# A change to a kernel

A Trainium2 kernel in raw Bass. Each change is traced through the code before it is run; then its result is given, and at the end why.

## The inputs

From the reference program:

~~~python
kernel_name = 'mk_decoder_preln_d1_seqx_r4_f2b62f'
~~~

The reference program's inputs, by name, type and shape:

~~~text
x: float32 [16, 128, 512]
ctx_2048: float32 [16, 128, 512]
mask_BxS2_ik0: int32 [16, 128]
L0_attn_time_maa_x: float32 [1, 1, 512]
L0_attn_time_maa_w: float32 [1, 1, 512]
L0_attn_time_maa_k: float32 [1, 1, 512]
L0_attn_time_maa_v: float32 [1, 1, 512]
L0_attn_time_maa_r: float32 [1, 1, 512]
L0_attn_time_maa_g: float32 [1, 1, 512]
L0_attn_time_maa_w1: float32 [512, 160]
L0_attn_time_maa_w2: float32 [5, 32, 512]
L0_attn_time_decay: float32 [1, 1, 512]
L0_attn_time_decay_w1: float32 [512, 64]
L0_attn_time_decay_w2: float32 [64, 512]
L0_attn_time_faaaa: float32 [8, 64]
L0_attn_W_r: float32 [512, 512]
L0_attn_W_k: float32 [512, 512]
L0_attn_W_v: float32 [512, 512]
L0_attn_W_g: float32 [512, 512]
L0_attn_W_o: float32 [512, 512]
L0_attn_ln_gamma: float32 [512]
L0_attn_ln_beta: float32 [512]
L0_xattn_Wq: float32 [512, 512]
L0_xattn_bq: float32 [512]
L0_xattn_Wk: float32 [512, 512]
L0_xattn_bk: float32 [512]
L0_xattn_Wv: float32 [512, 512]
L0_xattn_bv: float32 [512]
L0_xattn_Wo: float32 [512, 512]
L0_xattn_bo: float32 [512]
L0_xattn_ln_gamma: float32 [512]
L0_xattn_ln_beta: float32 [512]
L0_xattn_residual_scale: float32 []
L0_ffn_w1: float32 [2048, 512]
L0_ffn_b1: float32 [2048]
L0_ffn_w2: float32 [512, 2048]
L0_ffn_b2: float32 [512]
~~~

## The kernel

This version passes the check below. Parts that the changes do not touch are left out, as marked.

~~~python
from contextlib import ExitStack
import numpy as np
import concourse.bass as bass
from concourse import mybir
F32 = mybir.dt.float32
F32R = mybir.dt.float32r
BF16 = mybir.dt.bfloat16
I32 = mybir.dt.int32
I16 = mybir.dt.int16
ALU = mybir.AluOpType
ACT = mybir.ActivationFunctionType
AX_X = mybir.AxisListType.X
B, T, C = 16, 128, 512
P = 128
NC = C // P
# ... lines 16 to 21 stand in the diff
NF = FF // P
# ... lines 23 to 30 left out
def wide(ap, shape):
    return ap.to_broadcast(shape)
# ... lines 33 to 50 left out
def rwkv_phase(nc, a, x_out, persist):
    with ExitStack() as ctx:
        def sb(name, shape, dt=F32):
            return ctx.enter_context(nc.sbuf_tensor(name, shape, dt))
        semaphores = []
        def sem(name):
            semaphores.append(ctx.enter_context(nc.semaphore("r_" + name)))
# ... lines 58 to 68 stand in the diff
        gamma = sb("gamma", [P, NC])
        beta = sb("beta", [P, NC])
        vmean = sb("vmean", [P, NC * H])
        ident = sb("ident", [P, P])
# ... lines 73 to 75 left out
        xt = sb("xt", [P, 2, C])
# ... lines 77 to 83 stand in the diff
        stf = sb("stf", [P, 2, 6])
        mvf = sb("mvf", [P, 2, 2])
# ... lines 86 to 104 stand in the diff
        L = ctx.enter_context(nc.psum_tensor("L", [P, 2 * C], F32))
        wload = {n: sem(f"wload_{n}") for n in "krvgo"}
        wsplit_hi = sem("wsplit_hi")
        wsplit_lo = sem("wsplit_lo")
        cload = sem("cload")
        cload_late = sem("cload_late")
        setup = sem("setup")
        zeroed = sem("zeroed")
# ... lines 113 to 119 left out
        xnT_ready = sem("xnT_ready")
# ... lines 121 to 127 stand in the diff
        hi_ready = sem("hi_ready")
# ... lines 129 to 134 left out
        g_done, k_done, v_done, r_done = (sem(f"{n}_done") for n in "gkvr")
        g_tanh = sem("g_tanh")
        g_ready, k_ready, v_ready, r_ready = (sem(f"{n}_ready") for n in "gkvr")
        rk_ready = sem("rk_ready")
# ... lines 139 to 141 left out
        R_up = sem("R_up")
        K_up = sem("K_up")
        D_up = sem("D_up")
# ... lines 145 to 147 left out
        y_ready = sem("y_ready")
# ... lines 149 to 151 left out
        y_squared = sem("y_squared")
        y_sums = sem("y_sums")
# ... lines 154 to 157 left out
        z_gated = sem("z_gated")
        y_turned = sem("y_turned")
        zh_ready = sem("zh_ready")
        zl_ready = sem("zl_ready")
        o_done = sem("o_done")
        xr_in = sem("xr_in")
        x1_ready = sem("x1_ready")
        x1_out = sem("x1_out")
        wch_in = sem("wch_in")
        wch_used = sem("wch_used")
# ... lines 168 to 187 stand in the diff
            return t[:, :, :].rearrange("p k (b t) -> p (k b) t", b=2)
# ... lines 189 to 191 left out
        with nc.Block() as block:
            @block.sync
            def _(sp):
                sp.dma_start(xt[:, :, :], x_v[0]).then_inc(x_in, 16)
# ... lines 196 to 204 stand in the diff
                sp.dma_start(tdec[:, :], a["tdec"]).then_inc(cload_late, 16)
                sp.dma_start(masks[:, :, :], a["masks"]).then_inc(cload_late, 16)
# ... lines 207 to 235 stand in the diff
                for n in "kr":
                    pool.dma_start(chunks(stage[n]), weights_v[n]).then_inc(wload[n], 16)
                def up(r, i):
# ... lines 239 to 248 stand in the diff
                        for i in range(6):
# ... lines 250 to 252 left out
                        pool.tensor_tensor(PY[:, :, :].rearrange("p k t -> p (k t)").rearrange("p (g n) -> p g n", n=N),
                                           V[:, :, :].rearrange("p b (h n) -> p (b h) n", n=N),
# ... lines 255 to 267 stand in the diff
                pool.wait_ge(cload, 4 * 16)
                run(step)
            @block.scalar
            def _(act):
                def split_weight(n):
                    act.wait_ge(wload[n], 16)
# ... lines 274 to 283 stand in the diff
                    if p > 0:
                        act.wait_ge({"k": k_done, "v": v_done, "g": g_done, "r": r_done}[n], p)
# ... lines 286 to 289 left out
                def step(n, p, q, r):
# ... lines 291 to 297 left out
                    if f:
# ... lines 299 to 301 left out
                        else:
                            act.wait_ge(zeroed, 1)
                        act.activation(xn_now(), X1[:, :].rearrange("p (g t) -> p g t", t=T), ACT.Copy).then_inc(xnT_ready, 1)
# ... lines 305 to 345 stand in the diff
                            act.activation(D[:, 2 * T * k:2 * T * (k + 1)].rearrange("p (b t) -> p b t", b=2),
                                           X2[:, :].rearrange("p (b k t) -> p k b t", b=2, k=NC)[:, k, :, :], ACT.Exp,
# ... lines 348 to 359 left out
                    if t_:
                        act.wait_ge(z_gated, r + 1)
                        if s_:
                            act.wait_ge(r_done, q + 1)
                        elif r == PAIRS - 1:
# ... lines 365 to 371 stand in the diff
                            act.wait_ge(y_done, q)
                            act.wait_ge(bonus_v, q)
                        act.activation(V[:, :, :].rearrange("p b c -> p (b c)"), X0[:, :], ACT.Copy).then_inc(v_ready, 1)
                    if first:
# ... lines 376 to 382 stand in the diff
                            act.wait_ge(z_gated, q)
                        act.activation(S[:, :, :].rearrange("p k t -> p (k t)"), X0[:, :], ACT.Tanh, scale=0.5).then_inc(g_tanh, 1)
# ... lines 385 to 391 left out
            def _(pe):
# ... lines 393 to 405 stand in the diff
                    for k in range(NC):
# ... lines 407 to 416 left out
                    return mm
# ... lines 418 to 426 stand in the diff
                            pe.wait_ge(x1_ready, r)
                    elif i > 1 or r > 0:
                        pe.wait_ge(A_part, STEPS * r + i - 1)
                    ps = level_ps(i)
# ... lines 431 to 440 stand in the diff
                    if t_:
                        if r == 0:
# ... lines 443 to 449 stand in the diff
                                               start=True, stop=True)
                        mm.then_inc(bonus_done, 1)
                    if f:
                        pe.wait_ge(xn_ready, 2 * (p + 1))
# ... lines 454 to 460 stand in the diff
# ... lines 461 to 463 left out
                    if s_:
                        if q == 0:
                            pe.wait_ge(wsplit_lo, 1)
# ... lines 467 to 473 stand in the diff
                    if s_:
# ... lines 475 to 477 left out
                    if s_:
                        channel_major("k", X0, 2)
# ... lines 480 to 488 stand in the diff
                    if s_:
# ... lines 490 to 497 stand in the diff
# ... lines 498 to 510 left out
                    if t_:
                        level(r, 6)
                        pe.wait_ge(A_part, STEPS * (r + 1))
# ... lines 514 to 524 stand in the diff
# ... lines 525 to 536 left out
                        for k in range(NC):
                            for b in range(2):
                                rows = slice(D_DECAY * b, D_DECAY * b + D_DECAY)
# ... lines 540 to 542 left out
# ... lines 543 to 549 stand in the diff
                    if t_:
# ... lines 551 to 557 left out
                    if s_:
# ... lines 559 to 565 stand in the diff
                    if s_:
# ... lines 567 to 570 left out
                        for m in range(NC):
# ... lines 572 to 578 stand in the diff
                            pe.wait_ge(wsplit_lo, 5)
# ... lines 580 to 586 left out
            def _(dve):
# ... lines 588 to 609 left out
                def maa_x(p):
# ... lines 611 to 613 left out
# ... lines 614 to 620 stand in the diff
# ... lines 621 to 626 left out
                    else:
# ... lines 628 to 638 stand in the diff
                    dve.wait_ge(hi_ready, 4 * p + j)
                    xh, xl = half["wkvgr"[j]]
# ... lines 641 to 648 stand in the diff
# ... lines 649 to 651 left out
                    dve.wait_ge(level_done, STEPS * r + i + 1)
# ... lines 653 to 667 stand in the diff
                    accept(i)
                heads = [P, 2 * H, N]
                def by_head(t):
                    return t[:, :, :].rearrange("p b (h n) -> p (b h) n", n=N)
                def y_front(r):
# ... lines 673 to 683 stand in the diff
                    dve.wait_ge(y_rstd, r + 1)
                    dve.tensor_tensor(by_head(y), by_head(y), wide(sm[:, 2, :].unsqueeze(2), heads), ALU.mult).then_inc(y_scaled, 1)
# ... lines 686 to 692 stand in the diff
                    dve.tensor_reduce(vmean[:, :], per_head, AX_X, ALU.add).then_inc(v_sums, 1)
                    dve.wait_ge(v_sums, 1)
                    dve.tensor_scalar(vmean[:, :], vmean[:, :], 1.0 / N, None, ALU.mult).then_inc(v_means, 1)
# ... lines 696 to 702 stand in the diff
                    dve.tensor_scalar(gamma[:, :], gamma[:, :], 0.5, None, ALU.mult).then_inc(setup, 1)
                    dve.tensor_scalar(beta[:, :], beta[:, :], 0.5, None, ALU.mult).then_inc(setup, 1)
                def step(n, p, q, r):
                    first = p == 0
                    f, s_, t_ = p is not None, q is not None, r is not None
# ... lines 708 to 713 left out
                    if f:
                        maa_x(p)
                        if first:
# ... lines 717 to 728 stand in the diff
# ... lines 729 to 740 left out
                    if f:
                        mix(p, 2)
# ... lines 743 to 752 stand in the diff
# ... lines 753 to 767 left out
# ... lines 768 to 785 stand in the diff
    with ExitStack() as ctx:
        def sb(name, shape, dt=F32):
            return ctx.enter_context(nc.sbuf_tensor(name, shape, dt))
        semaphores = []
        def sem(name):
            semaphores.append(ctx.enter_context(nc.semaphore("c_" + name)))
            return semaphores[-1]
# ... lines 793 to 817 left out
        K = sb("Kx", [P, NC, 2 * T])
# ... lines 819 to 827 left out
        xr = sb("cxr", [P, 2, C])
        wch = sb("cwch", [P, FF])
# ... lines 830 to 832 left out
        S = ctx.enter_context(nc.psum_tensor("Sc", [P, 4, C], F32))
        wload = {n: sem(f"wload_{n}") for n in "qkvo"}
        wsplit_hi = sem("wsplit_hi")
        wsplit_lo = sem("wsplit_lo")
        cload = sem("cload")
        cload_late = sem("cload_late")
        setup = sem("setup")
        wsum_done = sem("wsum_done")
        x_in, ctx_in, xr_in, x2_out, wch_in = (sem(n) for n in ("x_in", "ctx_in", "xr_in", "x2_out", "wch_in"))
# ... lines 842 to 846 left out
        q_ready, k_ready = sem("q_ready"), sem("k_ready")
# ... lines 848 to 862 left out
        x_v = x_out.rearrange("(n b) t c -> n t b c", b=2)
        ctx_v = a["ctx"].rearrange("(n b) t c -> n t b c", b=2)
        weights_v = {n: a["X" + n].rearrange("(k p) c -> p k c", p=P) for n in "qkvo"}
        E_flat = E[:, :, :, :, :].rearrange("p b j k t -> p (b j k t)")
        stage = {"q": E_flat[:, 0:NC * C], "k": E_flat[:, NC * C:], "v": E_flat[:, 0:NC * C], "o": E_flat[:, NC * C:]}
# ... lines 868 to 870 left out
        def chunks(t):
            return t.rearrange("p (k c) -> p k c", k=NC)
# ... lines 873 to 1147 left out
                    dve.tensor_scalar(below[:, :], wch[:, :], persist["bounds"][:, bass.ds(p + PAIRS, 1)], None, ALU.is_lt).then_inc(below_ready, 1)
# ... lines 1149 to 1212 left out
                        dve.tensor_scalar(persist["bounds"][:, at:at + 4], wide(ws[:, w:w + 1], [P, 4]), 0.5 - side, None, ALU.mult).then_inc(setup, 1)
                run_pipeline(dve, step, PAIRS, 4)
        clear(nc, semaphores)
def ffn_phase(nc, a, x_out, persist):
    with ExitStack() as ctx:
        def sb(name, shape, dt=F32):
            return ctx.enter_context(nc.sbuf_tensor(name, shape, dt))
        def sem(name):
            return ctx.enter_context(nc.semaphore("f_" + name))
# ... lines 1222 to 1246 left out
        xr = [sb(f"fxr{n}", [P, C]) for n in range(2)]
# ... lines 1248 to 1256 left out
        cload, biases_in, b1_in, rows_in = (sem(n) for n in ("cload", "biases_in", "b1_in", "rows_in"))
        x_in = [sem(f"x_in{n}") for n in range(2)]
        xr_in = [sem(f"xr_in{n}") for n in range(2)]
        out_out = [sem(f"out_out{n}") for n in range(2)]
        s_ident, s_unit, s_zero, s_b1 = (sem(n) for n in ("ident", "unit", "zero", "b1"))
# ... lines 1262 to 1268 left out
        x_v = x_out
# ... lines 1270 to 1493 left out
def decoder_layer(nc, a, out):
# ... lines 1495 to 1501 stand in the diff
        ffn_phase(nc, a, out, persist)
def kernel(**inputs):
    import concourse.bacc as bacc
    from concourse.bass_utils import run_bass_kernel_spmd
    def attn(name):
        return np.asarray(inputs["L0_attn_" + name])
    def chunked(v):
        v = np.asarray(v).reshape(-1, NC, P)
        return np.ascontiguousarray(v.transpose(2, 0, 1))
# ... lines 1511 to 1515 left out
    w1, w2 = np.asarray(inputs["L0_ffn_w1"]), np.asarray(inputs["L0_ffn_w2"])
    arrays = {
# ... lines 1518 to 1521 left out
        "w1": attn("time_maa_w1"),
# ... lines 1523 to 1529 stand in the diff
        "wff": np.concatenate([w1.T.reshape(NC, P, FF),
# ... lines 1531 to 1553 left out
~~~

## The check

Each version is built for the chip and then run in the instruction-level simulator with its race detector on. The run must end, and the outputs must be finite and agree with the reference within bounds. A version can fail by a data race, a semaphore race, a deadlock, NaN or inf, wrong values, a read of memory that it has not written, or a refusal by the build. The simulator fills memory that was never written with NaN and refuses most reads of bytes that still belong to an earlier tile.

## Change 1, to the kernel above

~~~diff
--- before.py
+++ after.py
@@ -16,6 +16,7 @@
 PAIRS = B // 2
 H, N = 8, 64
 D_MIX, D_DECAY = 32, 64
+MIX_ROWS = 3 * D_MIX + 2
 LEVELS = [1, 2, 4, 8, 16, 32, 64]
 XH, XD = 16, 32
 FF = 2048
@@ -58,11 +59,10 @@
             return semaphores[-1]
         W = {n: (sb(f"W{n}h", [P, NC, C], F32R), sb(f"W{n}l", [P, NC, C], F32R)) for n in "rkvgo"}
         w1 = sb("w1", [P, NC, 5 * D_MIX])
-        w2a = sb("w2a", [4 * D_MIX, C])
-        w2b = sb("w2b", [D_MIX, C])
+        w2s = sb("w2s", [MIX_ROWS, 5, C], F32R)
         wd1 = sb("wd1", [P, NC, D_DECAY])
         wd2 = sb("wd2", [2 * D_DECAY, C])
-        maa = sb("maa", [P, 6, NC])
+        maa = sb("maa", [P, NC])
         tdec = sb("tdec", [P, NC])
         usel = sb("usel", [P, NC, 2])
         bonus = sb("bonus", [P, NC])
@@ -77,7 +77,9 @@
         xnT = sb("xnT", [P, NC, 2, T + 1])
         xx = sb("xx", [P, NC, 2 * T])
         a4 = sb("a4", [P, 2 * T])
-        a1 = sb("a1", [D_MIX, 2 * T])
+        ah = sb("ah", [P, 2 * T], F32R)
+        al = sb("al", [P, 2 * T], F32R)
+        stack = sb("stack", [MIX_ROWS, 5, 2 * T], F32R)
         aw = [sb(f"aw{s}", [2 * D_DECAY, T]) for s in range(2)]
         xf = [sb(f"xf{s}", [P, NC, 2 * T]) for s in range(2)]
         half = {n: (sb(f"x{n}h", [P, NC, 2 * T], F32R), sb(f"x{n}l", [P, NC, 2 * T], F32R)) for n in "kvgr"}
@@ -86,19 +88,16 @@
         vef = sb("vef", [P, 2])
         rsf = sb("rsf", [P, 2])
         S = sb("S", [P, NC, 2 * T])
-        z = sb("z", [P, NC, 2 * T])
-        R = sb("R", [P, 2 * NC, T])
-        K = [sb(f"K{s}", [P, NC * 2 * T]) for s in range(2)]
+        R = sb("R", [P, 2 * NC, 2, T])
+        K = sb("K", [P, 2, NC * 2 * T])
         V = sb("V", [P, 2, C])
-        D = sb("D", [P, 2 * NC * 2 * T])
+        D = sb("D", [P, 3 * NC * T])
         PY = sb("PY", [P, NC, 2 * T])
         dg = sb("dg", [P, 2 * H])
-        A = sb("A", [P, 2, 2, NC, T])
+        A = sb("A", [P, 2, NC, 2, T])
         y = sb("y", [P, 2, C])
-        ysq = sb("ysq", [P, 2, C])
         sm = sb("sm", [P, 3, 2 * H])
-        xr = sb("xr", [P, 2, C])
-        wch = sb("wch", [P, FF // 2])
+        wch = sb("wch", [P, FF // 4])
         X0 = ctx.enter_context(nc.psum_tensor("X0", [P, 2 * C], F32))
         X1 = ctx.enter_context(nc.psum_tensor("X1", [P, 2 * C], F32))
         X2 = ctx.enter_context(nc.psum_tensor("X2", [P, 2 * C], F32))
@@ -121,7 +120,15 @@
         xx_ready = sem("xx_ready")
         xxx_ready = sem("xxx_ready")
         a_done = sem("a_done")
-        a_ready = sem("a_ready")
+        a_tanh = sem("a_tanh")
+        a_hi = sem("a_hi")
+        a_lo = sem("a_lo")
+        stacked = sem("stacked")
+        g_stacked = sem("g_stacked")
+        w2_in = sem("w2_in")
+        w2_hi, w2_lo = sem("w2_hi"), sem("w2_lo")
+        w2_stacked = sem("w2_stacked")
+        ones_ready = sem("ones_ready")
         m_done = sem("m_done")
         mix_ready = sem("mix_ready")
         xf_ready = sem("xf_ready")
@@ -168,20 +175,29 @@
         x_v = a["x"].rearrange("(n b) t c -> n t b c", b=2)
         o_v = x_out.rearrange("(n b) t c -> n t b c", b=2)
         weights_v = {n: a["W" + n].rearrange("(k p) c -> p k c", p=P) for n in "kgvro"}
-        A_flat = A[:, :, :, :, :].rearrange("p a b k t -> p (a b k t)")
-        stage = {"k": A_flat, "r": D[:, :], "v": A_flat, "g": D[:, :], "o": A_flat}
+        A_flat = A[:, :, :, :, :].rearrange("p b k a t -> p (b k a t)")
+        K_flat = K[:, :, :].rearrange("p s n -> p (s n)")
+        ysq = PY[:, :, :].rearrange("p k t -> p (k t)").rearrange("p (b c) -> p b c", b=2)
+        z = y[:, :, :].rearrange("p b c -> p (b c)").rearrange("p (k t) -> p k t", k=NC)
+        w2_pieces = ((PY[:, :, :].rearrange("p k t -> p (k t)"), half["v"][0], half["r"][0], 0, 2),
+                     (y[:, :, :].rearrange("p b c -> p (b c)"), half["v"][1], half["r"][1], 2, 4),
+                     (S[:, :, :].rearrange("p k t -> p (k t)"), half["g"][0], half["g"][1], 4, 5))
+        stage = {"k": A_flat, "r": K_flat, "v": A_flat, "g": K_flat, "o": A_flat}
         split_order = "krvgo"
         STEPS = len(LEVELS)
         def chunks(t):
             return t.rearrange("p (k c) -> p k c", k=NC)
-        D_at = [sum(2 * NC * T >> j for j in range(i)) for i in range(STEPS)]
+        def D_all(i):
+            at = 2 * NC * T * (i % 2)
+            return D[:, at:at + (2 * NC * T >> i)]
         def level_D(i, side):
-            n = 2 * NC * T >> i
-            return D[:, D_at[i]:D_at[i] + n].rearrange("p (n two) -> p n two", two=2)[:, :, side]
+            return D_all(i).rearrange("p (n two) -> p n two", two=2)[:, :, side]
+        def R_head(par):
+            return R[N * par:N * par + N, :, par, :]
         def tokens(t, i, side):
             return t.rearrange("p (n two m) -> p n two m", two=2, m=LEVELS[i])[:, :, side, :]
         def level_ps(i):
-            return (L, X2)[i % 2][:, :].rearrange("p (a b k t) -> p a b k t", a=2, b=2, k=NC)
+            return (L, X2)[i % 2][:, :].rearrange("p (b k a t) -> p b k a t", a=2, b=2, k=NC)
         def xn_now():
             return xnT[:, :, :, 1:T + 1].rearrange("p k b t -> p (k b) t")
         def eights(t):
@@ -196,9 +212,12 @@
                 sp.dma_start(ident[:, :], a["ident"]).then_inc(cload, 16)
                 sp.dma_start(mhalf[:, :], a["mhalf"]).then_inc(cload, 16)
                 sp.dma_start(w1[:, :, :], a["w1"].rearrange("(k p) f -> p k f", p=P)).then_inc(cload, 16)
-                sp.dma_start(maa[:, :, :], a["maa"]).then_inc(cload, 16)
-                sp.dma_start(w2a[:, :], a["w2"][0:4 * D_MIX, :]).then_inc(cload_late, 16)
-                sp.dma_start(w2b[:, :], a["w2"][4 * D_MIX:5 * D_MIX, :]).then_inc(cload_late, 16)
+                sp.dma_start(maa[:, :], a["maa"]).then_inc(cload, 16)
+                for raw, _, _, j0, j1 in w2_pieces:
+                    piece = raw[0:D_MIX, 0:C * (j1 - j0)].rearrange("d (j c) -> d j c", c=C)
+                    sp.dma_start(piece, a["w2"].rearrange("(j d) c -> d j c", d=D_MIX)[:, j0:j1, :]).then_inc(w2_in, 16)
+                    sp.dma_start(raw[D_MIX:D_MIX + 1, 0:C * (j1 - j0)].rearrange("d (j c) -> d j c", c=C),
+                                 a["maar"].rearrange("(d j) c -> d j c", d=1)[:, j0:j1, :]).then_inc(w2_in, 16)
                 sp.dma_start(wd1[:, :, :], a["wd1"].rearrange("(k p) f -> p k f", p=P)).then_inc(cload_late, 16)
                 sp.dma_start(wd2[0:D_DECAY, :], a["wd2"]).then_inc(cload_late, 16)
                 sp.dma_start(wd2[D_DECAY:2 * D_DECAY, :], a["wd2"]).then_inc(cload_late, 16)
@@ -207,29 +226,36 @@
                 sp.dma_start(gamma[:, :], a["gamma"]).then_inc(cload_late, 16)
                 sp.dma_start(beta[:, :], a["beta"]).then_inc(cload_late, 16)
                 sp.dma_start(bonus[:, :], a["u"]).then_inc(cload_late, 16)
+                def load_part(p, part):
+                    if p > 0 or part > 0:
+                        sp.wait_ge(wch_used, 4 * p + part)
+                    sp.dma_start(wch[:, :], a["wff"][p, :, FF // 4 * part:FF // 4 * (part + 1)]).then_inc(wch_in, 16)
                 def step(n, p, q, r):
-                    if r is not None:
-                        if r > 0:
-                            sp.wait_ge(x1_ready, r)
-                            sp.dma_start(o_v[r - 1], xr[:, :, :]).then_inc(x1_out, 16)
-                            sp.wait_ge(x1_out, 16 * r)
-                        sp.dma_start(xr[:, :, :], x_v[r]).then_inc(xr_in, 16)
+                    if r is not None and r > 0:
+                        sp.wait_ge(x1_ready, r)
+                        sp.dma_start(o_v[r - 1], y[:, :, :]).then_inc(x1_out, 16)
                     if n is not None and n > 0:
                         sp.wait_ge(xn_turned, n)
                         sp.dma_start(xt[:, :, :], x_v[n]).then_inc(x_in, 16)
+                    if p == 0:
+                        for i, w in enumerate("vg"):
+                            sp.wait_ge(wsplit_lo, i + 1)
+                            sp.dma_start(chunks(stage[w]), weights_v[w]).then_inc(wload[w], 16)
                     if p is not None:
-                        if p > 0:
-                            sp.wait_ge(wch_used, 2 * p)
-                        sp.dma_start(wch[:, :], a["wff"][p, :, 0:FF // 2]).then_inc(wch_in, 16)
+                        load_part(p, 0)
+                        load_part(p, 1)
                         if p == 0:
-                            for i, w in enumerate("vgo"):
-                                sp.wait_ge(wsplit_lo, i + 1)
-                                sp.dma_start(chunks(stage[w]), weights_v[w]).then_inc(wload[w], 16)
-                        sp.wait_ge(wch_used, 2 * p + 1)
-                        sp.dma_start(wch[:, :], a["wff"][p, :, FF // 2:]).then_inc(wch_in, 16)
+                            sp.wait_ge(wsplit_lo, 3)
+                            sp.dma_start(chunks(stage["o"]), weights_v["o"]).then_inc(wload["o"], 16)
+                        load_part(p, 2)
+                    if r is not None:
+                        sp.wait_ge(zl_ready, r + 1)
+                        sp.dma_start(y[:, :, :], x_v[r]).then_inc(xr_in, 16)
+                    if p is not None:
+                        load_part(p, 3)
                 run(step)
                 sp.wait_ge(x1_ready, PAIRS)
-                sp.dma_start(o_v[PAIRS - 1], xr[:, :, :]).then_inc(x1_out, 16)
+                sp.dma_start(o_v[PAIRS - 1], y[:, :, :]).then_inc(x1_out, 16)
                 sp.wait_ge(x1_out, 16 * PAIRS)
             @block.gpsimd
             def _(pool):
@@ -239,10 +265,11 @@
                     pool.wait_ge(level_done, STEPS * r + i + 1)
                     if i == 0:
                         pool.wait_ge(decay_ready, r + 1)
+                        pool.wait_ge(rk_ready, r + 1)
                     else:
                         pool.wait_ge(D_up, 5 * r + i)
                         pool.wait_ge(K_up, 6 * r + i)
-                    left = tokens(K[r % 2][:, :], i, 0)
+                    left = tokens(K[:, r % 2, :], i, 0)
                     pool.tensor_tensor(left, left, wide(level_D(i, 1).unsqueeze(2), left.shape), ALU.mult).then_inc(K_up, 1)
                 def step(n, p, q, r):
                     if r is not None:
@@ -255,13 +282,16 @@
                                            wide(dg[:, :].unsqueeze(2), [P, 2 * H, N]), ALU.mult).then_inc(bonus_v, 1)
                         pool.wait_ge(y_var, r + 1)
                         pool.tensor_tensor(sm[:, 2, :], sm[:, 1, :], mhalf[:, 0:2 * H], ALU.pow).then_inc(y_rstd, 1)
-                    if q is not None:
-                        pool.wait_ge(k_ready, q + 1)
-                        pool.wait_ge(r_ready, q + 1)
-                        if q > 0:
-                            pool.wait_ge(y_ready, q)
-                        pool.tensor_tensor(PY[:, :, :].rearrange("p k t -> p (k t)"), R[:, :, :].rearrange("p g t -> p (g t)"),
-                                           K[q % 2][:, :], ALU.mult).then_inc(rk_ready, 1)
+                    if p == 0:
+                        pool.wait_ge(w2_hi, 3)
+                        pool.wait_ge(w2_lo, 3)
+                        for _, high, low, j0, j1 in w2_pieces:
+                            for at, src in ((0, high), (D_MIX, high), (2 * D_MIX, low)):
+                                pool.dma_start(w2s[at:at + D_MIX, j0:j1, :].rearrange("d j c -> d (j c)"),
+                                             src[0:D_MIX, :, :].rearrange("d k t -> d (k t)")[:, 0:C * (j1 - j0)]).then_inc(w2_stacked, 16)
+                            for at, src in ((3 * D_MIX, high), (3 * D_MIX + 1, low)):
+                                pool.dma_start(w2s[at:at + 1, j0:j1, :].rearrange("d j c -> d (j c)"),
+                                             src[D_MIX:D_MIX + 1, :, :].rearrange("d k t -> d (k t)")[:, 0:C * (j1 - j0)]).then_inc(w2_stacked, 16)
                     if n is not None:
                         pool.wait_ge(var_eps, n + 1)
                         pool.tensor_tensor(rsf[:, :], vef[:, :], mhalf[:, 0:2], ALU.pow).then_inc(rstd, 1)
@@ -274,10 +304,33 @@
                     if n == "v":
                         act.wait_ge(v_centered, 1)
                     act.activation(W[n][0][:, :, :], chunks(stage[n]), ACT.Copy).then_inc(wsplit_hi, 1)
-                def abs_sum(p, half_chunk):
-                    act.wait_ge(wch_in, 32 * p + 16 * (half_chunk + 1))
-                    act.activation(wch[:, :], wch[:, :], ACT.Abs,
-                                   accum_out=persist["abs_sum"][:, p * 2 + half_chunk:p * 2 + half_chunk + 1]).then_inc(wch_used, 1)
+                def abs_sum(p, part):
+                    act.wait_ge(wch_in, 64 * p + 16 * (part + 1))
+                    at = 4 * p + part
+                    act.activation(wch[:, :], wch[:, :], ACT.Abs, accum_out=persist["abs_sum"][:, at:at + 1]).then_inc(wch_used, 1)
+                def stack_rows(j, at, src):
+                    act.activation(stack[at:at + D_MIX, j, :], src[D_MIX * j:D_MIX * j + D_MIX, :], ACT.Copy).then_inc(stacked, 1)
+                def stack_inputs(p):
+                    act.wait_ge(a_done, p + 1)
+                    if p > 0:
+                        act.wait_ge(m_done, 5 * p)
+                        act.wait_ge(g_stacked, 3 * p)
+                    act.activation(a4[:, :], X1[:, 0:2 * T], ACT.Tanh).then_inc(a_tanh, 1)
+                    act.wait_ge(a_tanh, 2 * p + 1)
+                    act.activation(ah[:, :], a4[:, :], ACT.Copy).then_inc(a_hi, 1)
+                    stack_rows(0, 0, a4)
+                    stack_rows(0, 2 * D_MIX, a4)
+                    act.wait_ge(a_lo, p + 1)
+                    stack_rows(0, D_MIX, al.bitcast(F32))
+                    for j in range(1, 4):
+                        stack_rows(j, 0, a4)
+                        stack_rows(j, 2 * D_MIX, a4)
+                        stack_rows(j, D_MIX, al.bitcast(F32))
+                    act.wait_ge(stacked, 12 * (p + 1))
+                    act.activation(a4[0:D_MIX, :], X1[0:D_MIX, C:C + 2 * T], ACT.Tanh).then_inc(a_tanh, 1)
+                    act.wait_ge(a_tanh, 2 * (p + 1))
+                    for at in (0, 2 * D_MIX):
+                        act.activation(stack[at:at + D_MIX, 4, :], a4[0:D_MIX, :], ACT.Copy).then_inc(g_stacked, 1)
                 def hi(p, j):
                     n = "wkvgr"[j]
                     act.wait_ge(xf_ready, 5 * p + j + 1)
@@ -305,41 +358,45 @@
                         if first:
                             split_weight("k")
                             split_weight("r")
+                            for i, (raw, high, _, j0, j1) in enumerate(w2_pieces):
+                                act.wait_ge(w2_in, 6 * 16)
+                                act.activation(high[0:D_MIX + 1, :, :].rearrange("d k t -> d (k t)")[:, 0:C * (j1 - j0)],
+                                               raw[0:D_MIX + 1, 0:C * (j1 - j0)], ACT.Copy).then_inc(w2_hi, 1)
                     if s_:
                         act.wait_ge(k_done, q + 1)
-                        if q > 1:
+                        if q == 0:
+                            act.wait_ge(wsplit_lo, 4)
+                        elif q > 1:
                             act.wait_ge(level_done, STEPS * (q - 1))
-                            act.wait_ge(rk_ready, q - 1)
-                        act.activation(K[q % 2][:, :], X0[:, :], ACT.Copy).then_inc(k_ready, 1)
-                    if f:
-                        act.wait_ge(a_done, p + 1)
-                        if p > 0:
-                            act.wait_ge(m_done, 5 * p)
-                        act.activation(a4[:, :], X1[:, 0:2 * T], ACT.Tanh).then_inc(a_ready, 1)
-                        act.activation(a1[:, :], X1[0:D_MIX, C:C + 2 * T], ACT.Tanh).then_inc(a_ready, 1)
+                        act.activation(K[:, q % 2, :], X0[:, :], ACT.Copy).then_inc(k_ready, 1)
+                    if f:
+                        stack_inputs(p)
                         act.wait_ge(wd1_done, p + 1)
                         if p > 1:
                             act.wait_ge(wd2_done, p - 1)
                         act.activation(aw[p % 2][:, :], X1[:, 0:T], ACT.Tanh).then_inc(aw_ready, 1)
                         hi(p, 1)
                         abs_sum(p, 0)
+                        abs_sum(p, 1)
                     if t_:
                         act.wait_ge(y_ready, r + 1)
-                        act.activation(ysq[:, :, :], y[:, :, :], ACT.Square).then_inc(y_squared, 1)
+                        act.activation(ysq, y[:, :, :], ACT.Square).then_inc(y_squared, 1)
                     if first:
                         split_weight("v")
                     if s_:
                         act.wait_ge(r_done, q + 1)
                         if q > 0:
                             act.wait_ge(level_done, STEPS * q)
-                            act.wait_ge(rk_ready, q)
-                        act.activation(R[:, :, :].rearrange("p g t -> p (g t)"), X1[:, :], ACT.Copy).then_inc(r_ready, 1)
+                        else:
+                            act.wait_ge(zeroed, 2)
+                        for par in range(2):
+                            act.activation(R_head(par), X1[N * par:N * par + N, :].rearrange("p (g t) -> p g t", t=T), ACT.Copy).then_inc(r_ready, 1)
                         act.wait_ge(wd2_done, q + 1)
                         if q == 0:
                             act.wait_ge(wsplit_lo, 4)
-                            act.wait_ge(cload_late, 10 * 16)
+                            act.wait_ge(cload_late, 8 * 16)
                         else:
-                            act.wait_ge(R_up, 6 * q)
+                            act.wait_ge(R_up, 12 * q)
                             act.wait_ge(K_up, 6 * q)
                             act.wait_ge(D_up, 5 * q)
                         for k in range(NC):
@@ -365,7 +422,7 @@
                             act.wait_ge(r_done, PAIRS)
                         if r > 0:
                             act.wait_ge(o_done, r)
-                        act.activation(half["r"][0][:, :, :], z[:, :, :], ACT.Copy).then_inc(zh_ready, 1)
+                        act.activation(half["r"][0][:, :, :], z, ACT.Copy).then_inc(zh_ready, 1)
                     if s_:
                         act.wait_ge(v_done, q + 1)
                         if q > 0:
@@ -376,7 +433,8 @@
                         split_weight("g")
                     if f:
                         hi(p, 2)
-                        abs_sum(p, 1)
+                        abs_sum(p, 2)
+                        abs_sum(p, 3)
                     if s_:
                         act.wait_ge(g_done, q + 1)
                         if q > 0:
@@ -393,13 +451,18 @@
                 def turn(out, in_):
                     return pe.transpose(out, in_, ident[:, :])
                 def mix(p, j, ps):
+                    if j == 0:
+                        if p == 0:
+                            pe.wait_ge(w2_stacked, 15 * 16)
+                            pe.wait_ge(ones_ready, 1)
+                        pe.wait_ge(stacked, 12 * p + 3)
+                    elif j == 1:
+                        pe.wait_ge(stacked, 12 * (p + 1))
+                    elif j == 3:
+                        pe.wait_ge(g_stacked, 3 * (p + 1))
+                    at = (0, 1, 2, 4, 3)[j]
                     for k in range(NC):
-                        if j == 3:
-                            w, x = w2b[:, P * k:P * k + P], a1[:, :]
-                        else:
-                            at = D_MIX * min(j, 3)
-                            w, x = w2a[at:at + D_MIX, P * k:P * k + P], a4[at:at + D_MIX, :]
-                        mm = pe.matmul(ps[:, 2 * T * k:2 * T * (k + 1)], w, x, start=True, stop=True)
+                        mm = pe.matmul(ps[:, 2 * T * k:2 * T * (k + 1)], w2s[:, at, P * k:P * k + P], stack[:, at, :], start=True, stop=True)
                     mm.then_inc(m_done, 1)
                 def channel_major(n, ps, m):
                     xh, xl = half[n]
@@ -418,9 +481,9 @@
                 def level(r, i):
                     if i == 0:
                         pe.wait_ge(k_ready, r + 1)
-                        pe.wait_ge(r_ready, r + 1)
+                        pe.wait_ge(r_ready, 2 * (r + 1))
                     else:
-                        pe.wait_ge(R_up, 6 * r + i)
+                        pe.wait_ge(R_up, 12 * r + 2 * i)
                         pe.wait_ge(K_up, 6 * r + i)
                     if i == 1:
                         if r > 0:
@@ -431,10 +494,8 @@
                     for b in range(2):
                         for k in range(NC):
                             g = 2 * k + b
-                            for par in range(2):
-                                rows = slice(N * par, N * par + N)
-                                mm = pe.matmul(ps[:, par, b, k, :], K[r % 2][rows, T * g:T * g + T], tokens(R[rows, g, :], i, 1),
-                                               start=True, stop=True)
+                            mm = pe.matmul(ps[:, b, k, :, :].rearrange("p a t -> p (a t)"), K[:, r % 2, T * g:T * g + T],
+                                           tokens(R[:, g, :, :].rearrange("p a t -> p (a t)"), i, 1), start=True, stop=True)
                     mm.then_inc(level_done, 1)
                 def step(n, p, q, r):
                     f, s_, t_ = p is not None, q is not None, r is not None
@@ -443,7 +504,7 @@
                             pe.wait_ge(setup, 5)
                         pe.wait_ge(rk_ready, r + 1)
                         if r + 1 < PAIRS:
-                            pe.wait_ge(mix_ready, 5 * NC * (r + 2))
+                            pe.wait_ge(mix_ready, 5 * (r + 2))
                         for b in range(2):
                             for k in range(NC):
                                 mm = pe.matmul(X1[:, H * b + 2 * k:H * b + 2 * k + 2], PY[:, k, T * b:T * b + T], usel[:, k, :],
@@ -454,7 +515,7 @@
                         if t_:
                             pe.wait_ge(bonus_ready, r + 1)
                         elif p > 0:
-                            pe.wait_ge(mix_ready, 5 * NC * p)
+                            pe.wait_ge(mix_ready, 5 * p)
                         for k in range(NC):
                             for b in range(2):
                                 mm = turn(X1[:, (2 * k + b) * T:(2 * k + b + 1) * T], xt[:, b, P * k:P * k + P])
@@ -467,7 +528,7 @@
                         else:
                             pe.wait_ge(g_ready, q)
                         pe.wait_ge(lo_ready, 4 * q + 1)
-                        pe.wait_ge(mix_ready, 5 * NC * q + 3 * NC)
+                        pe.wait_ge(mix_ready, 5 * q + 3)
                         channel_major("k", X0, 0)
                     if t_:
                         level(r, 1)
@@ -480,9 +541,10 @@
                     if f:
                         pe.wait_ge(xxx_ready, NC * (p + 1))
                         pe.wait_ge(xnT_ready, p + 1)
-                        for out, c0, c1 in ((X1[:, 0:2 * T], 0, 4 * D_MIX), (X1[0:D_MIX, C:C + 2 * T], 4 * D_MIX, 5 * D_MIX)):
-                            for k in range(NC):
-                                mm = pe.matmul(out, w1[:, k, c0:c1], xf[0][:, k, :], start=k == 0, stop=k == NC - 1)
+                        for k in range(NC):
+                            pe.matmul(X1[:, 0:2 * T], w1[:, k, 0:4 * D_MIX], xf[0][:, k, :], start=k == 0, stop=k == NC - 1)
+                        for k in range(NC):
+                            mm = pe.matmul(X1[0:D_MIX, C:C + 2 * T], w1[:, k, 4 * D_MIX:5 * D_MIX], xf[0][:, k, :], start=k == 0, stop=k == NC - 1)
                         mm.then_inc(a_done, 1)
                     if t_:
                         level(r, 3)
@@ -490,8 +552,8 @@
                         channel_major("k", X0, 3).then_inc(k_done, 1)
                     if f:
                         if p == 0:
-                            pe.wait_ge(cload_late, 10 * 16)
-                        pe.wait_ge(a_ready, 2 * (p + 1))
+                            pe.wait_ge(cload_late, 8 * 16)
+                        pe.wait_ge(a_tanh, 2 * (p + 1))
                         mix(p, 0, X1)
                     if t_:
                         level(r, 4)
@@ -514,11 +576,11 @@
                         pe.wait_ge(v_ready, r + 1)
                         for b in range(2):
                             for h in range(H):
-                                mm = pe.matmul(X2[:, C * b + N * h:C * b + N * h + N], A[:, h % 2, b, h // 2, :],
+                                mm = pe.matmul(X2[:, C * b + N * h:C * b + N * h + N], A[:, b, h // 2, h % 2, :],
                                                V[:, b, N * h:N * h + N], start=True, stop=True)
                         mm.then_inc(y_done, 1)
                     if f:
-                        pe.wait_ge(mix_ready, 5 * NC * p + 2 * NC)
+                        pe.wait_ge(mix_ready, 5 * p + 2)
                         mix(p, 2, X0)
                     if s_:
                         pe.wait_ge(lo_ready, 4 * (q + 1))
@@ -543,7 +605,7 @@
                         if q == 0:
                             pe.wait_ge(wsplit_lo, 3)
                         if f:
-                            pe.wait_ge(mix_ready, 5 * NC * p + 3 * NC)
+                            pe.wait_ge(mix_ready, 5 * p + 3)
                         else:
                             pe.wait_ge(k_ready, q + 1)
                         token_major("v", half["v"], X0, 0)
@@ -559,7 +621,8 @@
                         token_major("v", half["v"], X0, 1).then_inc(v_done, 1)
                     if f:
                         if s_:
-                            pe.wait_ge(r_ready, q + 1)
+                            pe.wait_ge(r_ready, 2 * (q + 1))
+                            pe.wait_ge(rk_ready, q + 1)
                         else:
                             pe.wait_ge(aw_ready, p + 1)
                         mix(p, 3, X1)
@@ -572,7 +635,7 @@
                             mm = channel_major("g", X0, m)
                         mm.then_inc(g_done, 1)
                     if f:
-                        pe.wait_ge(mix_ready, 5 * NC * p + 4 * NC)
+                        pe.wait_ge(mix_ready, 5 * p + 4)
                         mix(p, 4, X1)
                     if t_:
                         if r == 0:
@@ -614,7 +677,7 @@
                     for k in range(NC):
                         dve.scalar_tensor_tensor(
                             xf[0][:, k, :].rearrange("p (b t) -> p b t", b=2), xx[:, k, :].rearrange("p (b t) -> p b t", b=2),
-                            maa[:, 0, k:k + 1], xnT[:, k, :, 1:T + 1], ALU.mult, ALU.add).then_inc(xxx_ready, 1)
+                            maa[:, k:k + 1], xnT[:, k, :, 1:T + 1], ALU.mult, ALU.add).then_inc(xxx_ready, 1)
                 def mix(p, j):
                     dve.wait_ge(m_done, 5 * p + j + 1)
                     if j == 0:
@@ -628,11 +691,10 @@
                         dve.wait_ge(hi_ready, 4 * p + j - 2)
                         dve.wait_ge(lo_ready, 4 * p + j - 2)
                     ps = (X1, X0, X0, X1, X1)[j]
-                    for k in range(NC):
-                        dve.scalar_tensor_tensor(xf[(j + 1) % 2][:, k, :], ps[:, 2 * T * k:2 * T * (k + 1)], maa[:, j + 1, k:k + 1],
-                                                 xx[:, k, :], ALU.add, ALU.mult).then_inc(mix_ready, 1)
+                    dve.tensor_tensor(xf[(j + 1) % 2][:, :, :].rearrange("p k t -> p (k t)"), ps[:, :],
+                                      xx[:, :, :].rearrange("p k t -> p (k t)"), ALU.mult).then_inc(mix_ready, 1)
                 def xf_sum(p, j):
-                    dve.wait_ge(mix_ready, 5 * NC * p + NC * (j + 1))
+                    dve.wait_ge(mix_ready, 5 * p + j + 1)
                     out = xf[(j + 1) % 2]
                     dve.tensor_tensor(eights(out), eights(out), xn_now(), ALU.add).then_inc(xf_ready, 1)
                 def lo(p, j):
@@ -641,8 +703,8 @@
                     dve.tensor_tensor(xl[:, :, :], xf[(j + 1) % 2][:, :, :], xh[:, :, :].bitcast(F32), ALU.subtract).then_inc(lo_ready, 1)
                 def accept(i):
                     m = LEVELS[i]
-                    out = A[:, :, :, :, :].rearrange("p a b k (n two m) -> p (a b k) n two m", two=2, m=m)[:, :, :, 1, :]
-                    got = level_ps(i).rearrange("p a b k (n m) -> p (a b k) n m", m=m)
+                    out = A[:, :, :, :, :].rearrange("p b k a (n two m) -> p (b k a) n two m", two=2, m=m)[:, :, :, 1, :]
+                    got = level_ps(i).rearrange("p b k a (n m) -> p (b k a) n m", m=m)
                     mask = wide(masks[:, i, :].rearrange("p (n m) -> p n m", m=m).unsqueeze(1), [P, 4 * NC, HALF // m, m])
                     dve.copy_predicated(out, mask, got).then_inc(A_part, 1)
                 def level(r, i):
@@ -653,15 +715,15 @@
                     if i < 6:
                         if i == 0:
                             dve.wait_ge(decay_ready, r + 1)
-                            dve.wait_ge(rk_ready, r + 1)
                         else:
-                            dve.wait_ge(R_up, 6 * r + i)
+                            dve.wait_ge(R_up, 12 * r + 2 * i)
                             dve.wait_ge(D_up, 5 * r + i)
-                        right = tokens(R[:, :, :].rearrange("p g t -> p (g t)"), i, 1)
-                        dve.tensor_tensor(right, right, wide(level_D(i, 0).unsqueeze(2), right.shape), ALU.mult).then_inc(R_up, 1)
+                        for par in range(2):
+                            right = R_head(par).rearrange("p g (n two m) -> p g n two m", two=2, m=LEVELS[i])[:, :, :, 1, :]
+                            decay = level_D(i, 0)[N * par:N * par + N, :].rearrange("p (g n) -> p g n", g=2 * NC)
+                            dve.tensor_tensor(right, right, wide(decay.unsqueeze(3), right.shape), ALU.mult).then_inc(R_up, 1)
                         if i < 5:
-                            n = 2 * NC * T >> (i + 1)
-                            dve.tensor_tensor(D[:, D_at[i + 1]:D_at[i + 1] + n], level_D(i, 0), level_D(i, 1), ALU.mult).then_inc(D_up, 1)
+                            dve.tensor_tensor(D_all(i + 1), level_D(i, 0), level_D(i, 1), ALU.mult).then_inc(D_up, 1)
                     if i > 0:
                         dve.wait_ge(A_part, STEPS * r + i)
                     absorb(i)
@@ -673,11 +735,24 @@
                     dve.wait_ge(y_done, r + 1)
                     dve.wait_ge(bonus_v, r + 1)
                     if r > 0:
-                        dve.wait_ge(y_turned, r)
+                        dve.wait_ge(x1_out, 16 * r)
                     dve.tensor_tensor(y[:, :, :].rearrange("p b c -> p (b c)"), X2[:, :], PY[:, :, :].rearrange("p k t -> p (k t)"), ALU.add).then_inc(y_ready, 1)
+                def rk(q):
+                    dve.wait_ge(r_done, q + 1)
+                    dve.wait_ge(k_ready, q + 1)
+                    dve.tensor_tensor(PY[:, :, :].rearrange("p k t -> p (k t)"), X1[:, :], K[:, q % 2, :], ALU.mult).then_inc(rk_ready, 1)
+                def lower_stack(p):
+                    dve.wait_ge(a_hi, p + 1)
+                    if p > 0:
+                        dve.wait_ge(stacked, 12 * p)
+                    dve.tensor_tensor(al[:, :], a4[:, :], ah[:, :].bitcast(F32), ALU.subtract).then_inc(a_lo, 1)
+                def lower_g(p):
+                    dve.wait_ge(g_stacked, 3 * p + 2)
+                    dve.tensor_tensor(stack[D_MIX:2 * D_MIX, 4, :], a4[0:D_MIX, :], stack[0:D_MIX, 4, :].bitcast(F32),
+                                      ALU.subtract).then_inc(g_stacked, 1)
                 def y_stats(r):
                     dve.wait_ge(y_squared, r + 1)
-                    dve.tensor_reduce(sm[:, 0, :], by_head(ysq), AX_X, ALU.add).then_inc(y_sums, 1)
+                    dve.tensor_reduce(sm[:, 0, :], ysq.rearrange("p b (h n) -> p (b h) n", n=N), AX_X, ALU.add).then_inc(y_sums, 1)
                     dve.wait_ge(y_sums, r + 1)
                     dve.tensor_scalar(sm[:, 1, :], sm[:, 0, :], 1.0 / N, EPS_WKV, ALU.mult, ALU.add).then_inc(y_var, 1)
                 def y_scale(r):
@@ -686,7 +761,7 @@
                 def z_gate(r):
                     dve.wait_ge(z_affine, NC * (r + 1))
                     dve.wait_ge(g_ready, r + 1)
-                    dve.tensor_tensor(z[:, :, :], z[:, :, :], S[:, :, :], ALU.mult).then_inc(z_gated, 1)
+                    dve.tensor_tensor(z, z, S[:, :, :], ALU.mult).then_inc(z_gated, 1)
                 def center_v():
                     per_head = stage["v"].rearrange("p (g n) -> p g n", n=N)
                     dve.wait_ge(wload["v"], 16)
@@ -696,7 +771,7 @@
                     dve.wait_ge(v_means, 1)
                     dve.tensor_tensor(per_head, per_head, wide(vmean[:, :].unsqueeze(2), [P, NC * H, N]), ALU.subtract).then_inc(v_centered, 1)
                 def prepare():
-                    dve.wait_ge(cload_late, 10 * 16)
+                    dve.wait_ge(cload_late, 8 * 16)
                     dve.wait_ge(setup, 1)
                     for par in range(2):
                         dve.tensor_copy(usel[N * par:N * par + N, :, par], bonus[N * par:N * par + N, :]).then_inc(setup, 1)
@@ -717,12 +792,22 @@
                             split_weight("k")
                             split_weight("r")
                             prepare()
+                            for raw, high, low, j0, j1 in w2_pieces:
+                                dve.wait_ge(w2_hi, 3)
+                                cut = slice(0, C * (j1 - j0))
+                                dve.tensor_tensor(low[0:D_MIX + 1, :, :].rearrange("d k t -> d (k t)")[:, cut], raw[0:D_MIX + 1, cut],
+                                                  high[0:D_MIX + 1, :, :].rearrange("d k t -> d (k t)")[:, cut].bitcast(F32),
+                                                  ALU.subtract).then_inc(w2_lo, 1)
                     if t_:
                         level(r, 2)
+                    if f:
+                        lower_stack(p)
+                    if t_:
                         level(r, 3)
                     if f:
                         mix(p, 0)
                         xf_sum(p, 0)
+                        lower_g(p)
                     if t_:
                         level(r, 4)
                     if f:
@@ -743,10 +828,13 @@
                         xf_sum(p, 2)
                     if t_:
                         y_stats(r)
+                    if s_:
+                        rk(q)
+                    if t_:
                         y_scale(r)
                         z_gate(r)
                         dve.wait_ge(zh_ready, r + 1)
-                        dve.tensor_tensor(half["r"][1][:, :, :], z[:, :, :], half["r"][0][:, :, :].bitcast(F32), ALU.subtract).then_inc(zl_ready, 1)
+                        dve.tensor_tensor(half["r"][1][:, :, :], z, half["r"][0][:, :, :].bitcast(F32), ALU.subtract).then_inc(zl_ready, 1)
                     if f:
                         mix(p, 3)
                         if first:
@@ -768,18 +856,21 @@
                     if t_:
                         dve.wait_ge(o_done, r + 1)
                         dve.wait_ge(xr_in, 16 * (r + 1))
-                        flat = xr[:, :, :].rearrange("p b c -> p (b c)")
+                        flat = y[:, :, :].rearrange("p b c -> p (b c)")
                         dve.tensor_tensor(flat, flat, X2[:, :], ALU.add).then_inc(x1_ready, 1)
                     if f:
                         if first:
                             split_weight("o")
                             dve.wait_ge(wsplit_lo, 5)
                             dve.memset(A_flat, 0.0).then_inc(zeroed, 1)
-                            dve.wait_ge(zeroed, 2)
+                            dve.wait_ge(zeroed, 3)
                         lo(p, 4)
                 dve.memset(usel[:, :, :], 0.0).then_inc(setup, 1)
                 dve.memset(xnT[:, :, :, :], 0.0).then_inc(zeroed, 1)
+                dve.memset(R[:, :, :, :], 0.0).then_inc(zeroed, 1)
                 dve.wait_ge(cload, 4 * 16)
+                dve.tensor_scalar(stack[3 * D_MIX:MIX_ROWS, :, :].rearrange("d j t -> d (j t)"),
+                                  wide(ident[3 * D_MIX:MIX_ROWS, 0:1], [2, 5 * 2 * T]), 0.0, 1.0, ALU.mult, ALU.add).then_inc(ones_ready, 1)
                 run(step)
         clear(nc, semaphores)
 def cross_phase(nc, a, x_out, persist):
@@ -1495,7 +1586,7 @@
     with ExitStack() as ctx:
         def sb(name, shape, dt=F32):
             return ctx.enter_context(nc.sbuf_tensor(name, shape, dt))
-        persist = {"abs_sum": sb("abs_sum", [P, 2 * PAIRS]), "bounds": sb("bounds", [P, 2 * PAIRS]), "wscale": sb("wscale", [P, 2])}
+        persist = {"abs_sum": sb("abs_sum", [P, 4 * PAIRS]), "bounds": sb("bounds", [P, 2 * PAIRS]), "wscale": sb("wscale", [P, 2])}
         rwkv_phase(nc, a, out, persist)
         persist["wq"] = sb("wq", [P, PAIRS, FF], BF16)
         cross_phase(nc, a, out, persist)
@@ -1523,7 +1614,8 @@
         "w2": attn("time_maa_w2").reshape(5 * D_MIX, C),
         "wd1": attn("time_decay_w1"),
         "wd2": attn("time_decay_w2"),
-        "maa": chunked(np.concatenate([attn("time_maa_" + n).reshape(1, C) for n in "xwkvrg"])),
+        "maa": chunked(attn("time_maa_x"))[:, 0],
+        "maar": np.concatenate([attn("time_maa_" + n).reshape(1, C) for n in "wkvrg"]),
         "tdec": chunked(attn("time_decay"))[:, 0],
         "u": attn("time_faaaa").reshape(NC, 2, N).transpose(1, 2, 0).reshape(P, NC),
         "gamma": chunked(attn("ln_gamma"))[:, 0], "beta": chunked(attn("ln_beta"))[:, 0],
~~~

### Trace

1. Hunks in order.
- Constants: `MIX_ROWS = 98`.
- Buffers: `w2a`/`w2b` become `w2s`; `maa` shrinks; `a1` goes; `ah`, `al`, `stack` come. `z`, `ysq`, `xr` become views of `y`, `PY`, `y`. `R` gains a parity plane, `K` becomes one tensor, `D` and `wch` shrink, and `A` is permuted.
- Semaphores: `a_ready` is replaced by `a_tanh`, `a_hi`, `a_lo`, `stacked`, `g_stacked`, plus the `w2_*` set and `ones_ready`.
- SP: w2 pieces, quarter chunks of `wff`, and x reloaded into `y`.
- Pool: 15 copies into `w2s`; the rk product leaves.
- ACT: `stack_inputs`, w2 high parts, two R copies.
- PE: stacked mix, full-row level matmuls, new counts.
- DVE: one-op mix, ping-pong `D`, `rk`, `lower_stack`, `lower_g`, w2 low parts, R memset, ones.
- Host: `maar`; persist: `abs_sum` of 32 columns.

2. Space, in bytes per partition. Added: `w2s` 10240, `ah`+`al` 2048, `stack` 5120, `R` 4096, total 21504. Removed: `w2a`+`w2b` 4096, `a1` 1024, `z` 4096, `D` 2048, `ysq` 4096, `xr` 4096, `wch` 2048, total 21504. `maa` loses 80 and `abs_sum` gains 64. The RWKV phase is level; the cross phase gains 64 bytes, whose total is not printed.

3. Mix algebra. `w2s` rows are high, high, low, maa-high, maa-low. `stack` rows are high at 0, low at 32, high at 64, ones at 96 and 97. The product is ah·wh + al·wh + ah·wl + maa. The map `(0, 1, 2, 4, 3)[j]` takes kernel order wkvgr to host order wkvrg, which `maar` follows. DVE then multiplies by `xx`, as (m+maa)·xx did before.

4. Who fills `w2s`? SP posts six `w2_in` completions and ACT waits `6 * 16`, the full sum. ACT writes highs, DVE waits `w2_hi, 3`, and Pool waits `w2_hi, 3` and `w2_lo, 3`. Pool issues 3 pieces × 5 = 15 DMAs; PE waits `15 * 16`. Piece width is 1024, 1024, 512 columns, within NC·2T = 1024. The staging halves are first overwritten by `hi(0, 1)` or later, which needs `xf_ready` and so DVE mix 1, PE mix 0 and `w2_stacked`. Both sides are F32R, and Pool issues the copies, as a cast into F32R needs.

5. Ones: DVE writes partitions 96–97 from `ident` after `cload`; PE waits `ones_ready`. Later stack writes cover rows 0–95 only, so the ones survive all eight pairs.

6. Stack handshake, p=0: `a_tanh` 1, `a_hi` 1, two row copies, then ACT waits `a_lo, 1`; DVE `lower_stack` follows level 2 and needs only `a_hi`. Third copy gives `stacked` 3, matching `12 * p + 3`; all four give 12. The g tanh overwrites `a4[0:32]` after `stacked` 12, and `a_lo` covers DVE's read. `g_stacked` goes to 2 by ACT, DVE's `lower_g` waits `3p+2` and makes 3. At p=1 ACT waits `m_done 5` and `g_stacked 3` before touching `a4`; at p=7 they are 35 and 21. `lower_g` reads two SBUF tensors at partition 0, one quadrant, so the Vector engine warning in the Trainium skill does not apply. PE's mix 0 overwrites X1 only after `a_tanh` 2(p+1).

7. Ping-pong `D`: D0 at 0–1023, D1 at 1024–1535, D2 at 0–255. Could D2 overwrite D0 while Pool still reads it? DVE writes D2 at i=1 after `level_done` 7r+2; PE's level 1 waits `K_up, 6r+1`, Pool's i=0 product. D3 over D1 follows from level 2 and `K_up` 6r+2; the last, D5 over D3 at i=4, from level 4 and `K_up` 6r+4. DVE's own reads are covered by `R_up 12r+2i` and `D_up`. Refill waits 12q, 6q, 5q.

8. `R` layout: rows 64·par sit in plane par, and the memset zeroes the rest. ACT waits `zeroed, 2`; all increments come from DVE in order, so 2 means xnT and R. Matmul output [a=2, 64] is 128 columns, and `tokens` over 256 yields 128. Offsets for b,k stay within one bank. `A[:, b, h // 2, h % 2, :]` matches. R_head decay: 8 groups × (128 >> (i+1)) columns, equal to n for each m. `r_ready` is 2 per pair and waits use 2(r+1).

9. `K_flat` staging: r, then g after `wsplit_lo` 2. ACT's K write for q=0 waits `wsplit_lo, 4`, after g's low part. For q>1, `level_done 7(q-1)` covers pair q−2, whose Pool update waited `rk_ready`.

10. `PY` life: w2 raw; `rk`; bonus matmul; Pool bonus; `y_front` reads it; ACT squares into it after `y_ready`; `y_stats` waits `y_sums`; then `rk(q)`. Each link is ordered, though Pool's wait before its PY write is partly unseen.

11. `y` life: `y_front` waits `x1_out, 16 * r`; y is turned, z is written over it (that wait is left out), gated, split high and low; SP reloads after `zl_ready, r + 1`, and zl waited `zh_ready`. The add gives `x1_ready` and SP stores. Final `x1_out` 128 is met.

12. SP blocking. p=0: v and g loads wait `wsplit_lo` 1 and 2, then parts 0 and 1; o waits 3. ACT splits v after `abs_sum(0,1)`, and both quarters have been issued by then. Parts 2 and 3 follow. With t_, part 3 waits for `zl_ready`; ACT's zh precedes `abs_sum(p,2)`. No cycle appears. Counts: `wch_in` 64p+16(part+1), `wch_used` 4p+part.

13. `rk` reads X1 on DVE after `r_done`, while ACT copies X1 into `R` after `r_done` too. Is either ordered after the other? No printed wait does so; `y_squared` only covers an earlier ACT operation. The Trainium skill's PSUM page counts simultaneous reads by two engines on one bank and quadrant as a collision. No bytes change, though, and PE's next write waits `r_ready, 2 * (q + 1)` and `rk_ready, q + 1`. This remains the exposed spot: a hazard on silicon, while a detector built on conflicting writes would not see it.

14. `rk` also sits before `y_scale`. In the printed PE order, neither k nor r completion waits on z, so no deadlock shows. Without f at the end, the next printed bonus write waits `rk_ready`.

15. `abs_sum` doubles to 32 columns, with 4 per chunk, so the first 16 belong to w1 and the last 16 to w2. Its reader is left out; a fixed split at 8 would give wrong scales, but a split by half would not.

16. Weighing: the handshakes, counts, aliases and algebra close. The riskiest new access is DVE's X1 read beside ACT's, closed against PE by `pe.wait_ge(rk_ready, q + 1)` but not against ACT's read. The unseen `abs_sum` reader comes second. The forecast is a pass, with a PSUM bank conflict as the main alternative.

Verdict before the run: it passes the check (chance of passing: 68 in 100).

### Result

The version failed with a data race.

~~~text
PsumBankConflict: PSUM bank conflict (core 0): DVE READ(X1) and the earlier Activation READ(X1) both use PSUM bank 2, partitions 0-31, and nothing orders them: the earlier instruction is Activation instruction #59 and engine DVE is only synchronized with Activation instructions through #56.
Prior Instruction I-560 : ACT Activation wait:S[r_zeroed]>=2 out=[dt.float32@R_set:[[2048, 64], [256, 8], [1, 128]]] in=[dt.float32@X1_set:[[1024, 64], [1, 1024]], 0, 1, 0] func=ActivationFunctionType.Copy  update:S[r_r_ready]++1
Current Instruction I-4401 : DVE TensorTensor wait:S[r_k_ready]>=1 out=[dt.float32@PY_set:[[1024, 128], [1, 1024]]] in=[dt.float32@X1_set:[[1024, 128], [1, 1024]], dt.float32@K_set:[[2048, 128], [1, 1024]]] op=AluOpType.mult  update:S[r_rk_ready]++1
~~~

## Trying a fix

Step 13 named this fault: `rk` and the `R` copies both read X1 after `r_done`. The message's Activation #59 is a copy on rows 0-63; DVE's `k_ready` wait reaches only #56. Bank 2, partitions 0-31, is shared. `rk` must wait for both `r_ready` increments.

~~~diff
--- before.py
+++ after.py
@@ -740,4 +740,5 @@
                 def rk(q):
                     dve.wait_ge(r_done, q + 1)
+                    dve.wait_ge(r_ready, 2 * (q + 1))
                     dve.wait_ge(k_ready, q + 1)
                     dve.tensor_tensor(PY[:, :, :].rearrange("p k t -> p (k t)"), X1[:, :], K[:, q % 2, :], ALU.mult).then_inc(rk_ready, 1)
~~~

Two `r_ready` increments per pair put both ACT reads before DVE's read; `rk_ready` then also covers them for the next bonus write into X1. The copies need `r_done`, `level_done` and `zeroed`, none of which waits on this `rk`, so no cycle appears. No space or arithmetic changes. The remaining risk is a later fault that the early stop hid, such as the unprinted `abs_sum` reader or an unprinted `y` or `PY` wait. Chance of passing: 77 in 100.

The patched version passed the check.

The pass bears out step 13's missing order, and both `R` copies now precede `rk`'s read. It is a cure, giving up the overlap of those reads; `r_done` and `k_ready` there become redundant. False is "`k_ready` wait reaches only #56": with the pair in front present, `stack_inputs` and the `aw` activation put 18 ACT instructions between the `K` copy and `hi(p, 1)`, so the `k_ready` wait stops well before #56, and another wait reaches it. The patched version was not run on a chip.

## Why change 1 failed

The PSUM page of the Trainium skill keeps engines apart by bank and quadrant, reads against reads included, so a read that changes no byte still needs an order.

The old code had Pool multiply `R` by `K` in SBUF after `r_ready`, so ACT alone read X1 at this point.

A chip is at risk whenever the two reads meet in one bank and quadrant: the same page reports error status 1004 and mostly wrong data for colliding readers. This kernel was not run on one.

The trace in hindsight. Step 13 went wrong, at its last sentence. It found the pair and cited the page's rule, then assumed that "a detector built on conflicting writes would not see it". Nothing printed describes the detector that way. Step 16 then ranked this certain missing order below a pass.

Step 15's worry about `abs_sum` is not what failed; the patched version has the same 32 columns.

To carry over. When a change makes an operation read or write PSUM, or moves such an operation to another engine, check that it is ordered against every other engine's access to that bank and quadrant, reads included; a shared wait on the producer gives no such order.
